# A change to a kernel

A Trainium2 kernel in raw Bass for eight cores. Each change is traced through the code before it is run; then its result is given, and at the end why.

## The inputs

From the reference program:

~~~python
kernel_name = 'mk_conv_preact_d2_conv_nhwc256_80073b'
_drawn_inputs = setup_inputs
def setup_inputs(seed: int = 0):
    np.random.seed(seed)
    _w = jnp.asarray
    def _rec_inputs():
        import jax
        import jax.numpy as jnp
        _gk = jax.random.key(seed)
        x = -0.000125 + 0.9999 * jax.random.normal(jax.random.fold_in(_gk, 1), (8, 128, 128, 256), jnp.float32)
        return x
    x = _rec_inputs()
    def _L0_conv_setup():
        import jax, jax.numpy as jnp
        import numpy as np
        B, H, W, C = (8, 128, 128, 256)
        key = jax.random.key(seed)
        k1, k2 = jax.random.split(key)
        x = jax.random.normal(k1, (B, H, W, C), dtype=jnp.float32)
        gamma = jax.random.normal(k2, (), dtype=jnp.float32)
        return {'x': x, 'gamma': gamma}
    _L0_conv_all = _L0_conv_setup()
    _L0_conv_in = {k: v for k, v in _L0_conv_all.items() if k in ('gamma', )}
    del _L0_conv_all
    def _L1_conv_setup():
        import jax, jax.numpy as jnp
        import numpy as np
        B, H, W, C = (32, 64, 64, 256)
        CROP = 48
        ITER_N = 5
        def _conv2d_same(y, w, b):
            out = jax.lax.conv_general_dilated(y, w, window_strides=(1, 1), padding='SAME', dimension_numbers=('NHWC', 'HWIO', 'NHWC'))
            return out + b
        key = jax.random.key(seed)
        k0, k1, k2 = jax.random.split(key, 3)
        x = jax.random.normal(k0, (B, H, W, C), dtype=jnp.float32)
        w1 = jax.random.normal(k1, (3, 3, C, C), dtype=jnp.float32) * 0.02
        b1 = jnp.zeros((C,), dtype=jnp.float32)
        w2 = jax.random.normal(k2, (3, 3, C, C), dtype=jnp.float32) * 0.02
        b2 = jnp.zeros((C,), dtype=jnp.float32)
        return {'x': x, 'w1': w1, 'b1': b1, 'w2': w2, 'b2': b2}
    _L1_conv_all = _L1_conv_setup()
    _L1_conv_in = {k: v for k, v in _L1_conv_all.items() if k in ('w1', 'b1', 'w2', 'b2', )}
    del _L1_conv_all
    return {
        "x": x,
        "L0_conv_gamma": _L0_conv_in["gamma"],
        "L1_conv_w1": _L1_conv_in["w1"],
        "L1_conv_b1": _L1_conv_in["b1"],
        "L1_conv_w2": _L1_conv_in["w2"],
        "L1_conv_b2": _L1_conv_in["b2"],
    }
def setup_inputs(seed=0):
    import zlib
    import numpy as np
    out = dict(_drawn_inputs(seed))
    spreads = {'L1_conv_b1': (0.0, 0.8), 'L1_conv_b2': (0.0, 0.3)}
    factors = {'L1_conv_w1': 200.0, 'L1_conv_w2': 8.0}
    for name, (base, spread) in spreads.items():
        noise = np.random.default_rng([zlib.crc32(name.encode()), seed]).standard_normal(out[name].shape)
        drawn = base * np.exp(spread * noise) if base else spread * noise
        out[name] = jnp.asarray(drawn.astype(out[name].dtype))
    for name, factor in factors.items():
        out[name] = (out[name] * factor).astype(out[name].dtype)
    return out
~~~

## The kernel

This version passes the check below. Parts that the changes do not touch are left out, as marked.

~~~python
import concourse.bass as bass
from concourse import mybir
from contextlib import ExitStack
f32 = mybir.dt.float32
f16 = mybir.dt.float16
ALU = mybir.AluOpType
ACT = mybir.ActivationFunctionType
AX = mybir.AxisListType
CORES = 8
H, W_, C = 128, 128, 256
N = H * W_
P = 128
KB = C // P
GN = C // 32
NG = C // GN
EPS = 1e-5
CROP = 48
CR0 = (H - CROP) // 2
M = CROP * CROP
NJ = M // C
MAXNEG = -3.0e38
NT = W_
CT = 8
AG = 4
GROUPS = NT // AG
HL = 4
KEEP = 8
CROP_CHUNKS = list(range(CR0 // CT, (CR0 + CROP) // CT))
OTHER_CHUNKS = [c for c in range(NT // CT) if c not in CROP_CHUNKS]
CHUNK_ORDER = OTHER_CHUNKS + CROP_CHUNKS
GROUP_ORDER = [c * (CT // AG) + i for c in CHUNK_ORDER for i in range(CT // AG)]
ALONE = (0, 1, 2, 3, GROUPS - 2, GROUPS - 1)
LOADS = [(GROUP_ORDER[g] * AG, AG if g in ALONE else CT) for g in range(GROUPS) if g in ALONE or g % 2 == 0]
LOAD_OF = [sum(i in ALONE or i % 2 == 0 for i in range(g + 1)) - 1 for g in range(GROUPS)]
KEPT = range(GROUPS - HL - KEEP, GROUPS - HL)
RING_PAIRS = [GROUP_ORDER[g] * (AG // 2) + i for g in range(GROUPS - HL, GROUPS) for i in range(AG // 2)]
OTHER_PAIRS = [c * (CT // 2) + i for c in OTHER_CHUNKS for i in range(CT // 2)]
CROP_PAIRS = [c * (CT // 2) + i for c in CROP_CHUNKS for i in range(CT // 2)]
T_PAIRS, STAGED_PAIRS = OTHER_PAIRS[:4], OTHER_PAIRS[4:]
STAGES = 4
DVE_SUMS = tuple(range(1, 30, 2))
PE_SUMS = tuple(g for g in range(GROUPS) if g not in DVE_SUMS)
FOLD_AFTER = GROUPS - 1
QUADRANT = 32
UNIT_ROWS = 9
UNITS = [(r, min(UNIT_ROWS, CROP - r)) for r in range(0, CROP, UNIT_ROWS)]
CROPMM = [(u, m) for u in range(len(UNITS)) for m in range(KB)]
CB = 3
HEADS_ACT = (0, 2, 4, 6, 8, 10)
TP_BANKS = ("TP0", "TP1")
GRAM_BANKS, CROP_BANKS, COV_BANKS = TP_BANKS + ("G0", "G1"), TP_BANKS + ("MAT",), TP_BANKS + ("ROW",)
MAX_BANKS = GRAM_BANKS + ("COL",)
ROOT_BANKS = TP_BANKS + ("ROW", "MAT")
CHAIN = [("asm", "RRRRRR", GRAM_BANKS), ("rank", "RRTT", MAX_BANKS), ("max", "TT", MAX_BANKS), ("sw", "E", TP_BANKS),
         ("crop1", "S", ()), ("crop3", "SE", CROP_BANKS), ("crop5", "S", ()), ("crop6", "E", CROP_BANKS), ("crop8", "S", ()),
         ("crop9", "E", CROP_BANKS), ("covs", "S" * 7, ()), ("cov", "E", TP_BANKS), ("casm", "EEE", COV_BANKS), ("norm", "SS", ROOT_BANKS)]
CHAIN += [(f"n{i}", "SSE" if i % 2 else "SSSE", ROOT_BANKS) for i in range(6)] + [(f"v{i}", "SSE", ROOT_BANKS) for i in range(4)]
CHAIN += [("w1", "EE", ROOT_BANKS), ("w2", "EE", ROOT_BANKS), ("gate", "EE", ROOT_BANKS)]
def steps_of(chain):
    n, plan, kinds = 0, {}, {"R": 0, "T": 0, "E": 0, "S": 0}
    for stage, kinds_here, _ in chain:
        plan[stage] = []
        for kind in kinds_here:
            plan[stage].append((n, kind, kinds[kind]))
            n, kinds[kind] = n + 1, kinds[kind] + 1
    assert [kinds[k] for k in "RTS"] == [len(RING_PAIRS), len(T_PAIRS), len(STAGED_PAIRS)], kinds
    return plan, kinds["E"]
STEPS, EARLY = steps_of(CHAIN)
ALL_STEPS = [step for stage, *_ in CHAIN for step in STEPS[stage]]
def banks_of(chain):
    used, bank_of, before = {}, [], []
    for stage, _, banks in chain:
        for n, kind, _ in STEPS[stage]:
            if kind == "S":
                bank_of.append(None)
                before.append(None)
                continue
            bank = min(banks, key=lambda b: used.get(b, -1))
            bank_of.append(bank)
            before.append(used.get(bank))
            used[bank] = n
    return bank_of, before
BANK_OF, BANK_BEFORE = banks_of(CHAIN)
LAST_R, LAST_T = (max(i for stage in ("asm", "rank", "max") for _, k, i in STEPS[stage] if k == kind) for kind in "RT")
EARLY_PAIRS = (T_PAIRS + CROP_PAIRS)[:EARLY]
LATE_PAIRS = (T_PAIRS + CROP_PAIRS)[EARLY:] + STAGED_PAIRS
WARM_UP = 24
OBANKS = 6
DVE_EARLY = 12
POOL_EARLY = EARLY - DVE_EARLY
LATE_STORES = [2] * ((len(LATE_PAIRS) - 2) // 2) + [1, 1]
def filling(**steps):
    def fill(stage):
        for n, kind, i in STEPS[stage]:
            if kind in steps:
                steps[kind](n, i)
    return fill
def build(nc, x, gamma, w1, b1, w2, b2, out):
# ... lines 99 to 102 left out
    with ctx:
        def sb(name, shape, dt=f32):
            return ctx.enter_context(nc.sbuf_tensor(name, shape, dt))
        def sem(name):
            return ctx.enter_context(nc.semaphore(name))
# ... lines 108 to 112 left out
        stage = kept[:, 0:STAGES * AG * 2 * C].rearrange("p (s q t c) -> p s q t c", s=STAGES, q=AG // 2, t=2)
        taken = [STAGES * AG * C]
        def over(n):
            words = kept[:, :].bitcast(f32)[:, taken[0]:taken[0] + n]
            taken[0] += n
            assert taken[0] <= KEEP * AG * C
            return words
        ghl = parts[:, :].rearrange("p (k j a c) -> p k j a c", k=KB, j=NJ, a=2)
        accp, accd = sb("accp", [P, AG * C]), sb("accd", [P, AG * C])
        e0, e1 = sb("e0", [P, 2 * C]), sb("e1", [P, 3 * P])
        dgm = sb("dgm", [P, KB, 2, P])
        ident, onesf = sb("ident", [P, P]), sb("onesf", [P, P])
        ident16 = sb("ident16", [P, P], f16)
        ident2 = sb("ident2", [P, 2, P])
        ones16, share = sb("ones16", [P, QUADRANT], f16), sb("share", [P, P])
        i15 = sb("i15", [P, KB, C])
        mask = sb("mask", [P, KB, NG])
        nhalf, half = sb("nhalf", [P, KB]), sb("half", [P, 1])
        vecol = sb("vecol", [P, KB])
        w1c, w2c = (over(KB * C).rearrange("p (k c) -> p k c", k=KB) for _ in range(2))
        b1c, b2c = sb("b1c", [P, KB]), sb("b2c", [P, KB])
        gam = sb("gam", [P, 1])
        gst, gst1 = sb("gst", [P, 2, NG]), sb("gst1", [P, 2, NG])
        sqm, ve = sb("sqm", [P, NG]), sb("ve", [P, NG])
        dgr = sb("dgr", [P, KB, P])
        nm_row, s_row, ns_row = sb("nm_row", [P, C]), over(C), over(C)
        bz_row, beta, unused = sb("bz_row", [P, C]), over(C), sb("unused", [P, C])
        alpha = over(C)
        c0 = sb("c0", [P, NG])
        picks = sb("picks", [P, 2, KB, NG])
        mcol, nmcol, shcol, r0col = (sb(n, [P, KB]) for n in ("mcol", "nmcol", "shcol", "r0col"))
        scol, mwcol, qcol, alphacol = (sb(n, [P, KB]) for n in ("scol", "mwcol", "qcol", "alphacol"))
        mx, nmx, den = sb("mx", [P, KB]), sb("nmx", [P, KB]), sb("den", [P, KB])
        rden, acol = sb("rden", [P, KB]), sb("acol", [P, KB])
        ycol, bzcol, r1col, nb1 = (sb(n, [P, KB]) for n in ("ycol", "bzcol", "r1col", "nb1"))
        stat = sb("stat", [P, 2, KB, P])
        Wm, wsp, wf = sb("Wm", [P, KB, C]), sb("wsp", [P, KB, 2, C], f16), sb("wf", [P, KB, 2, C], f16)
        scores_v, V_v, Q_v = (sb(n, [P, KB, C + 1]) for n in ("scores", "V", "Q"))
        scores, V, Q = (m[:, :, 0:C] for m in (scores_v, V_v, Q_v))
        Sc, dgW = (sb(n, [P, KB, C]) for n in ("Sc", "dgW"))
# ... lines 153 to 161 left out
        def bank(name):
            return ctx.enter_context(nc.psum_tensor(name, [P, 2 * C], f32))
        G0, G1, ROW, MAT, COL, X0 = (bank(n) for n in ("G0", "G1", "ROW", "MAT", "COL", "X0"))
        TP = [bank(f"TP{i}") for i in range(2)]
# ... lines 166 to 170 left out
        C_H, C_Z, C_TR, C_V = 0, 2, 4, 8
# ... lines 172 to 179 left out
        link_sem = sem("dve_link")
# ... lines 181 to 183 left out
        o_done, late_done = sem("o_done"), sem("late_done")
        stored_late, stored_early = sem("stored_late"), sem("stored_early")
        turned_kept = sem("turned_kept")
        turned = [sem(f"turned{i}") for i in range(STAGES)]
        sh_done, sl_done = sem("sh_done"), sem("sl_done")
        early_ps, early_done = sem("early_ps"), sem("early_done")
        scaled_pool, shifted_pool = sem("scaled_pool"), sem("shifted_pool")
        scaled_dve, shifted_dve = sem("scaled_dve"), sem("shifted_dve")
        e = {n: sem("e_" + n) for n in (
            "gsum_done gsum_read fold_d psum_done psum_read sums gram e0 e1 u0 u1 dgm diag ve r0 dgr0 r0row S Sc stat expo den W wsph wsp SW shw shw_read mw Q "
            "qrow ve1 r1 nb1 srow_ps cov c0e c1e cu0 cu1 td tr_ps itr trm sq covS cent A T0 y h1ps hb z zb ez dga alpha q wfh "
            "wf beta").split()}
        block = ctx.enter_context(nc.Block())
        def groups(row):
            return row.rearrange("p (g d) -> p g d", d=GN)
        def spread(cols):
            return cols.rearrange("p (g a) -> p g a", a=1).broadcast_to([P, NG, GN])
        def diag_blocks(k):
            blocks = (e0, e1)[k][:, :].rearrange("p (b c) -> p b c", c=P)
            return blocks[:, 1:3, :] if k else blocks[:, 0:3:2, :]
        def both_rows(row):
            return row[:, :].rearrange("p (a c) -> p a c", a=1).broadcast_to([P, 2, C])
        def split_x(q):
            both = xs[:, 2 * q:2 * q + 2, :].bitcast(f16)
            return both[:, :, 0:C], both[:, :, C:2 * C]
        def ns_bank(i, product, m, columns):
            return ns_ring[(2 * (2 * i + product) + m) % 3][:, 0:columns]
        def part(k, a):
            return xs[:, :, :].bitcast(f16)[:, :, (2 * a + k) * P:(2 * a + k + 1) * P]
        def half_of(g):
            return keep[:, g - KEPT[0]] if g in KEPT else hl[:, g % HL]
        def ring_before(g):
            return g - HL - KEEP if g >= KEPT[-1] else g - HL
        def staged(i):
            return stage[:, (i // 2) % STAGES, i % 2]
        def group_x(g):
            t0 = GROUP_ORDER[g] * AG
            return xs[:, t0:t0 + AG, :]
        @block.sync
        def _(sp):
# ... lines 224 to 237 left out
            sp.dma_start(b1c[:, :], b1.rearrange("(k p) -> p k", p=P),
                         allow_slow_non_contiguous=True).then_inc(small_in, 16)
            sp.dma_start(b2c[:, :], b2.rearrange("(k p) -> p k", p=P),
                         allow_slow_non_contiguous=True).then_inc(small_in, 16)
            for s in range(len(STAGED_PAIRS) // 2):
                t0 = 2 * STAGED_PAIRS[2 * s]
                sp.wait_ge(sl_done, 2 * s + 2)
                sp.dma_start_transpose(xs[:, t0:t0 + AG, :].bitcast(f16).rearrange("p t (b h) -> p (t b) h", h=P),
                                       stage[:, s % STAGES].rearrange("p q t c -> p (q t c)")).then_inc(turned[s % STAGES], 16)
            done = 0
            for n in LATE_STORES:
# ... lines 249 to 251 left out
                sp.dma_start(out_rows[:, t0:t0 + 2 * n, :], xs[:, t0:t0 + 2 * n, :]).then_inc(stored_late, 16)
            sp.wait_ge(stored_late, 16 * len(LATE_STORES))
            sp.wait_ge(stored_early, 16 * (EARLY // 2))
        @block.gpsimd
        def _(pool):
            g = nc.gpsimd
            g.memset(ident[:, :], 0.0)
            g.memset(ones16[:, :], 1.0)
            g.memset(share[:, :], 1.0 / QUADRANT)
            g.memset(onesf[:, :], 1.0)
            g.memset(mask[:, :, :], 1.0)
            g.memset(nhalf[:, :], -0.5)
            g.memset(half[:, :], 0.5).then_inc(pool_const, 1)
            pool.wait_ge(pool_const, 1)
            g.affine_select(out=ident[:, :], in_=ident[:, :], compare_op=ALU.not_equal, fill=1.0, base=0,
                            pattern=[[-1, P]], channel_multiplier=1).then_inc(pool_const, 1)
            g.affine_select(out=mask[:, :, :], in_=mask[:, :, :], compare_op=ALU.is_ge, fill=0.0, base=0,
                            pattern=[[P, KB], [-GN, NG]], channel_multiplier=1).then_inc(pool_const, 1)
            pool.wait_ge(pool_const, 3)
            g.affine_select(out=mask[:, :, :], in_=mask[:, :, :], compare_op=ALU.is_ge, fill=0.0, base=GN - 1,
                            pattern=[[-P, KB], [GN, NG]], channel_multiplier=-1).then_inc(pool_const, 1)
            pool.wait_ge(e["ve"], 1)
            g.tensor_tensor(r0col[:, :], vecol[:, :], nhalf[:, :], ALU.pow).then_inc(e["r0"], 1)
            pool.wait_ge(e["wsph"], 1)
            g.tensor_tensor(wsp[:, :, 1, :], Wm[:, :, :], wsp[:, :, 0, :], ALU.subtract).then_inc(e["wsp"], 1)
            pool.wait_ge(e["ve1"], 1)
            g.tensor_tensor(r1col[:, :], vecol[:, :], nhalf[:, :], ALU.pow).then_inc(e["r1"], 1)
# ... lines 279 to 293 left out
        def _(act):
            copy = lambda o, i: nc.scalar.activation(o, i, ACT.Copy)
            def t_step(n, i):
                q = OTHER_PAIRS[i]
                act.wait_ge(t_done, i + 1)
                copy(split_x(q)[0], step_banks[BANK_OF[n]][:, :].rearrange("p (t c) -> p t c", t=2)).then_inc(hT_done, 1)
            def e_step(n, i):
                q = EARLY_PAIRS[i]
                act.wait_ge(early_ps, i + 1)
                copy(xs[:, 2 * q:2 * q + 2, :], step_banks[BANK_OF[n]][:, :].rearrange("p (t c) -> p t c", t=2)).then_inc(early_done, 1)
            def r_step(n, i):
                t0 = 2 * RING_PAIRS[i]
                act.wait_ge(r_done, i + 1)
                copy(xs[:, t0:t0 + 2, :].bitcast(f16),
                     step_banks[BANK_OF[n]][:, :].bitcast(f16).rearrange("p (t c) -> p t c", t=2)).then_inc(r_copied, 1)
            def s_step(n, i):
                t0 = 2 * STAGED_PAIRS[i]
                if i // 2 >= STAGES:
                    act.wait_ge(turned[(i // 2) % STAGES], 16 * (i // 2 // STAGES))
                copy(staged(i)[:, :, 0:C], xs[:, t0:t0 + 2, :]).then_inc(sh_done, 1)
            fill = filling(R=r_step, T=t_step, E=e_step, S=s_step)
            def fill_after_unit(i):
                if f"crop{i}" in STEPS:
                    fill(f"crop{i}")
            for gr in range(GROUPS):
                act.wait_ge(x_in[LOAD_OF[gr]], 16)
                if gr >= HL and gr not in KEPT:
                    act.wait_ge(gram_read, ring_before(gr) + 1)
                copy(half_of(gr)[:, :, 0:C], group_x(gr)).then_inc(h_done, 1)
            act.wait_ge(e["psum_done"], 1)
            copy(accp[:, 0:2 * C], ROW[:, :]).then_inc(e["psum_read"], 1)
            act.wait_ge(e["gram"], 1)
            copy(e0[:, :], G0[:, :]).then_inc(e["e0"], 1)
            act.wait_ge(l_done, GROUPS)
            act.wait_ge(e["fold_d"], 1)
            fill("asm")
            act.wait_ge(e["expo"], 1)
            for k in range(KB):
                last = nc.scalar.activation(V[:, k, :], scores[:, k, :], ACT.Exp, bias=nmx[:, k:k + 1],
                                            scale=r0col[:, k:k + 1], accum_out=den[:, k:k + 1])
            last.then_inc(e["den"], 1)
            fill("rank")
            fill("max")
            fill("sw")
            act.wait_ge(e["nb1"], 1)
            for i, (u, m) in enumerate(CROPMM):
                row, rows = UNITS[u]
                n, c_0, cn = rows * CROP, row * CROP // NJ, rows * CROP // NJ
                act.wait_ge(crop_ps, i + 1)
                if i >= CB:
                    act.wait_ge(gl_done, i - CB + 1)
                nc.scalar.activation(g32[:, i % CB, 0:n].rearrange("p (h w) -> p h w", h=rows),
                                     crop_banks[i % CB][:, 0:n].rearrange("p (w h) -> p h w", h=rows), ACT.Identity,
                                     bias=nb1[:, m:m + 1], scale=r1col[:, m:m + 1]).then_inc(g32_done, 1)
                if i in HEADS_ACT:
                    act.wait_ge(g32_done, i + 1)
                    copy(ghl[:, m, :, 0, c_0:c_0 + cn],
                         g32[:, i % CB, 0:n].rearrange("p (c j) -> p j c", j=NJ)).then_inc(gh_done, 1)
                fill_after_unit(i)
            act.wait_ge(e["gsum_done"], 1)
            copy(accp[:, 0:2 * C], ROW[:, :]).then_inc(e["gsum_read"], 1)
            fill("covs")
            act.wait_ge(e["cov"], 1)
            copy(e0[:, :], G0[:, :]).then_inc(e["c0e"], 1)
            fill("cov")
            act.wait_ge(e["cent"], 1)
            act.wait_ge(e["itr"], 1)
            for k in range(KB):
                nc.scalar.activation(A[:, k, :], Sc[:, k, :], ACT.Identity, scale=itr[:, 0:1],
# ... lines 363 to 365 left out
            for i, P_next in enumerate((P1m, P2m, P3m)):
                act.wait_ge(mat_ps, 4 * i + 1)
                if i:
                    act.wait_ge(column_moved, i)
                copy(Q_v[:, 0, :], ns_bank(i, 0, 0, C + 1)).then_inc(mat_act, 1)
                fill(f"n{2 * i}")
                for m in range(KB):
                    act.wait_ge(mat_ps, 4 * i + 3 + m)
                    copy(P_next[:, m, :], ns_bank(i, 1, m, C)).then_inc(mat_act, 1)
                fill(f"n{2 * i + 1}")
            for st in ("v0", "v1", "v2", "v3", "w1"):
                fill(st)
            act.wait_ge(e["zb"], 1)
            nc.scalar.activation(qcol[:, :], qcol[:, :], ACT.Exp, scale=-1.0).then_inc(e["ez"], 1)
            fill("w2")
            act.wait_ge(e["wfh"], 1)
            copy(wf[:, :, 0, :], V[:, :, :]).then_inc(e["wf"], 1)
            fill("gate")
            for i in range(0, POOL_EARLY, 2):
                act.wait_ge(shifted_pool, i + 2)
                t0 = 2 * EARLY_PAIRS[i]
                act.dma_start(out_rows[:, t0:t0 + 4, :], xs[:, t0:t0 + 4, :]).then_inc(stored_early, 16)
                if i < DVE_EARLY:
                    act.wait_ge(shifted_dve, i + 2)
                    t0 = 2 * EARLY_PAIRS[POOL_EARLY + i]
                    act.dma_start(out_rows[:, t0:t0 + 4, :], xs[:, t0:t0 + 4, :]).then_inc(stored_early, 16)
        @block.vector
        def _(dve):
# ... lines 394 to 396 left out
            def link(ins):
                links[0] += 1
                ins.then_inc(link_sem, 1)
                dve.wait_ge(link_sem, links[0])
            def t_step(n, i):
                h, l = split_x(T_PAIRS[i])
                dve.wait_ge(hT_done, i + 1)
                tt(l, step_banks[BANK_OF[n]][:, :].rearrange("p (t c) -> p t c", t=2), h, ALU.subtract).then_inc(lT_done, 1)
            def s_step(n, i):
                t0 = 2 * STAGED_PAIRS[i]
                dve.wait_ge(sh_done, i + 1)
                tt(staged(i)[:, :, C:2 * C], xs[:, t0:t0 + 2, :], staged(i)[:, :, 0:C], ALU.subtract).then_inc(sl_done, 1)
            fill = filling(T=t_step, S=s_step)
            def fill_after_unit(i):
                if f"crop{i}" in STEPS:
                    fill(f"crop{i}")
            def column(dst, per_group):
                pick = picks[:, turn[0]]
                turn[0] = 1 - turn[0]
                link(tt(pick, mask[:, :, :],
                        per_group.rearrange("p (a g) -> p a g", a=1).broadcast_to([P, KB, NG]), ALU.mult))
                return v.reduce_sum(dst, pick, AX.X)
            def row_to_column(col, row):
                return [v.tensor_tensor_reduce(out=unused[:, k * P:(k + 1) * P], in0=row[:, k * P:(k + 1) * P], in1=ident[:, :],
                                               scale=1.0, scalar=0.0, op0=ALU.mult, op1=ALU.add, accum_out=col[:, k:k + 1])
                        for k in range(KB)]
            def pieces(product, names):
                e0_in, e1_in, sum0, sum1 = names
                dve.wait_ge(e[product], 1)
                cp(e1[:, :].rearrange("p (b c) -> p b c", c=P)[:, 0:3:2, :],
                   G1[:, P:3 * P].rearrange("p (b c) -> p b c", c=P)).then_inc(e[e1_in], 1)
                dve.wait_ge(e[e1_in], 1)
                tt(e1[:, P:2 * P], G1[:, 0:P], e1[:, 2 * P:3 * P], ALU.add).then_inc(e[sum1], 1)
                dve.wait_ge(e[e0_in], 1)
                tt(e0[:, 0:C], e0[:, 0:C], e0[:, C:2 * C], ALU.add).then_inc(e[sum0], 1)
                dve.wait_ge(e[sum0], 1)
                dve.wait_ge(e[sum1], 1)
            def whole():
                for k, piece in enumerate((e0, e1)):
                    last = tt(Sc[:, k, :], piece[:, 0:C], halves[k][:, 0:C], ALU.add)
                return last
            v.memset(accd[:, :], 0.0).then_inc(accd_done, 1)
            v.memset(i15[:, :, :], 0.0)
            link(v.memset(dgW[:, :, :], 0.0))
# ... lines 441 to 447 left out
            for gr in range(GROUPS):
# ... lines 449 to 453 left out
                if gr in DVE_SUMS:
                    dve.wait_ge(x_in[LOAD_OF[gr]], 16)
                    dve.wait_ge(accd_done, DVE_SUMS.index(gr) + 1)
                    acc = accd[:, :].rearrange("p (t c) -> p t c", t=AG)
                    tt(acc, acc, x_g, ALU.add).then_inc(accd_done, 1)
                if gr == FOLD_AFTER:
                    dve.wait_ge(accd_done, len(DVE_SUMS) + 1)
                    link(tt(accd[:, 0:2 * C], accd[:, 0:2 * C], accd[:, 2 * C:4 * C], ALU.add))
                    tt(accd[:, 0:C], accd[:, 0:C], accd[:, C:2 * C], ALU.add).then_inc(e["fold_d"], 1)
            pieces("gram", ("e0", "e1", "u0", "u1"))
            for k in range(KB):
                tt(dgm[:, k], diag_blocks(k), ident2[:, :, :], ALU.mult).then_inc(e["dgm"], 1)
            dve.wait_ge(e["S"], 1)
            link(whole())
            dve.wait_ge(e["sums"], 1)
            v.reduce_sum(gst[:, 0, :], groups(ROW[:, 0:C]), AX.X)
            for last in row_to_column(scol, ROW[:, 0:C]):
                link(last)
            dve.wait_ge(e["diag"], 1)
            link(v.reduce_sum(gst[:, 1, :], groups(COL[:, C:2 * C]), AX.X))
            link(ts(gst[:, :, :], gst[:, :, :], 1.0 / (GN * N), None, ALU.mult))
            mean = gst[:, 0, :]
            link(tt(sqm[:, :], mean, mean, ALU.mult))
            link(stt(out=ve[:, :], in0=gst[:, 1, :], scalar=EPS, in1=sqm[:, :], op0=ALU.add, op1=ALU.subtract))
            column(vecol[:, :], ve[:, :]).then_inc(e["ve"], 1)
            ts(groups(nm_row[:, :]), spread(mean), -1.0, None, ALU.mult)
            link(column(mcol[:, :], mean))
            ts(nmcol[:, :], mcol[:, :], -1.0, None, ALU.mult)
            link(stt(out=shcol[:, :], in0=mcol[:, :], scalar=-float(N), in1=scol[:, :], op0=ALU.mult, op1=ALU.add))
            dve.wait_ge(e["r0"], 1)
            for k in range(KB):
                last = ts(dgr[:, k, :], ident[:, :], r0col[:, k:k + 1], None, ALU.mult)
            last.then_inc(e["dgr0"], 1)
            for k in range(KB):
                last = stt(out=Sc[:, k, :], in0=nm_row[:, :], scalar=shcol[:, k:k + 1], in1=Sc[:, k, :], op0=ALU.mult, op1=ALU.add)
            link(last)
            for k in range(KB):
                last = stt(out=Sc[:, k, :], in0=ROW[:, 0:C], scalar=nmcol[:, k:k + 1], in1=Sc[:, k, :], op0=ALU.mult,
                           op1=ALU.add)
            last.then_inc(e["Sc"], 1)
            dve.wait_ge(e["r0row"], 1)
            dve.wait_ge(e["Sc"], 1)
            for k in range(KB):
                last = v.tensor_tensor_reduce(out=scores[:, k, :], in0=Sc[:, k, :], in1=MAT[:, 0:C], scale=1.0, scalar=MAXNEG,
                                              op0=ALU.mult, op1=ALU.max, accum_out=mx[:, k:k + 1])
            link(last)
            stt(out=nmx[:, :], in0=mx[:, :], scalar=-1.0, in1=r0col[:, :], op0=ALU.mult, op1=ALU.mult).then_inc(e["expo"], 1)
            for a, col in enumerate((mcol, shcol)):
                last = tt(stat[:, a], onesf[:, :].rearrange("p (a c) -> p a c", a=1).broadcast_to([P, KB, P]),
                          col[:, :].rearrange("p (n a) -> p n a", a=1).broadcast_to([P, KB, P]), ALU.mult)
            last.then_inc(e["stat"], 1)
            for k in range(KB):
                last = stt(out=dgW[:, k, k * P:(k + 1) * P], in0=ident[:, :], scalar=r0col[:, k:k + 1], in1=ident[:, :],
                           op0=ALU.mult, op1=ALU.add)
            link(last)
            dve.wait_ge(e["den"], 1)
            link(v.reciprocal(rden[:, :], den[:, :]))
            dve.wait_ge(gamma_in, 16)
# ... lines 512 to 516 left out
            dve.wait_ge(e["W"], 1)
            cp(wsp[:, :, 0, :], Wm[:, :, :]).then_inc(e["wsph"], 1)
            fill("rank")
            dve.wait_ge(e["SW"], 1)
            for k in range(KB):
                last = tt(Q[:, k, :], halves[k][:, 0:C], Wm[:, k, :], ALU.mult)
            last.then_inc(e["Q"], 1)
            dve.wait_ge(e["shw"], 1)
            v.reduce_sum(gst1[:, 0, :], groups(ROW[:, C:2 * C]), AX.X).then_inc(e["shw_read"], 1)
            fill("max")
            dve.wait_ge(e["qrow"], 1)
            link(v.reduce_sum(gst1[:, 1, :], groups(MAT[:, 0:C]), AX.X))
            link(ts(gst1[:, :, :], gst1[:, :, :], 1.0 / (GN * N), None, ALU.mult))
            ymean = gst1[:, 0, :]
            link(tt(sqm[:, :], ymean, ymean, ALU.mult))
            link(stt(out=ve[:, :], in0=gst1[:, 1, :], scalar=EPS, in1=sqm[:, :], op0=ALU.add, op1=ALU.subtract))
            column(vecol[:, :], ve[:, :]).then_inc(e["ve1"], 1)
            link(column(ycol[:, :], ymean))
            dve.wait_ge(e["mw"], 1)
            for last in row_to_column(mwcol, ROW[:, 0:C]):
                link(last)
            link(stt(out=bzcol[:, :], in0=mwcol[:, :], scalar=-1.0, in1=ycol[:, :], op0=ALU.mult, op1=ALU.subtract))
# ... lines 539 to 541 left out
            link(tt(c0[:, :], ymean, mean, ALU.add))
            dve.wait_ge(r_done, len(RING_PAIRS))
            for i, (u, m) in enumerate(CROPMM):
                row, rows = UNITS[u]
# ... lines 546 to 550 left out
                else:
                    link(cp(ghl[:, m, :, 0, c_0:c_0 + cn], g))
                tt(ghl[:, m, :, 1, c_0:c_0 + cn], g, ghl[:, m, :, 0, c_0:c_0 + cn], ALU.subtract).then_inc(gl_done, 1)
                fill_after_unit(i)
            fill("covs")
# ... lines 556 to 575 left out
            v.reciprocal(itr[:, 0:1], tr[:, 0:1]).then_inc(e["itr"], 1)
            ts(trm[:, 0:1], tr[:, 0:1], 1.0 / M, None, ALU.mult).then_inc(e["trm"], 1)
            for k in range(KB):
                dve.wait_ge(e["A"], k + 1)
# ... lines 580 to 583 left out
            def vector_in(make):
                mv[0] += 1
                dve.wait_ge(mv_ps, mv[0])
                make(COL[:, C_V + KB * mv[0]:C_V + KB * (mv[0] + 1)]).then_inc(mv_in, 1)
            def plain(dst):
                return lambda ps: cp(vec[:, dst, :], ps)
            def by_t(dst, src):
                def make(ps):
                    link(ts(hid[:, 0, :], src, 1.5, None, ALU.mult))
                    return stt(out=vec[:, dst, :], in0=ps, scalar=-0.5, in1=hid[:, 0, :], op0=ALU.mult, op1=ALU.add)
                return make
# ... lines 595 to 621 left out
            dve.wait_ge(e["sq"], 1)
            ts(vec[:, 0, :], vec[:, 8, :], sq[:, 0:1], 1.0 / C, ALU.mult, ALU.mult).then_inc(e["y"], 1)
            fill("v3")
            dve.wait_ge(e["h1ps"], 1)
            dve.wait_ge(small_in, 2 * 16)
            link(tt(hid[:, 0, :], COL[:, C_H:C_H + KB], b1c[:, :], ALU.add))
            ts(hid[:, 1, :], hid[:, 0, :], 0.0, None, ALU.max).then_inc(e["hb"], 1)
            fill("w1")
            dve.wait_ge(e["z"], 1)
            tt(qcol[:, :], COL[:, C_Z:C_Z + KB], b2c[:, :], ALU.add).then_inc(e["zb"], 1)
            dve.wait_ge(e["ez"], 1)
            link(ts(qcol[:, :], qcol[:, :], 1.0, None, ALU.add))
# ... lines 634 to 651 left out
            for i, q in enumerate(LATE_PAIRS):
                pair, step = POOL_EARLY + i // 4 * 2 + i % 2, i % 4 // 2
                if pair < EARLY:
                    dst = xs[:, 2 * EARLY_PAIRS[pair]:2 * EARLY_PAIRS[pair] + 2, :]
                    if step == 0:
                        tt(dst, dst, both_rows(COL[:, C:2 * C]), ALU.mult).then_inc(scaled_dve, 1)
                    else:
                        dve.wait_ge(scaled_dve, pair - POOL_EARLY + 1)
                        tt(dst, dst, both_rows(COL[:, 0:C]), ALU.add).then_inc(shifted_dve, 1)
                dve.wait_ge(o_done, i + 1)
                tt(xs[:, 2 * q:2 * q + 2, :], obanks[i % OBANKS][:, :].rearrange("p (t c) -> p t c", t=2),
                   both_rows(beta), ALU.add).then_inc(late_done, 1)
        @block.tensor
        def _(pe):
            mm = nc.tensor.matmul
            def free_bank(n):
                before = BANK_BEFORE[n]
                if before is not None:
                    _, kind, i = ALL_STEPS[before]
                    pe.wait_ge(dict(R=r_copied, T=lT_done, E=early_done)[kind], i + 1)
            def t_step(n, i):
                q = T_PAIRS[i]
                free_bank(n)
                for t in range(2):
                    for k in range(KB):
                        last = nc.tensor.transpose(step_banks[BANK_OF[n]][:, (KB * t + k) * P:(KB * t + k + 1) * P],
                                                   xs[:, 2 * q + t, k * P:(k + 1) * P], ident[:, :])
                last.then_inc(t_done, 1)
            def r_step(n, i):
                gr, j = GROUPS - HL + i // (AG // 2), i % (AG // 2)
                free_bank(n)
                ps = step_banks[BANK_OF[n]][:, :].bitcast(f16)
                for b in range(8):
                    last = nc.tensor.transpose(ps[:, b * P:(b + 1) * P],
                                               hl[:, gr % HL, 2 * j + b // 4, (b % 4) * P:(b % 4 + 1) * P], ident16[:, :])
                last.then_inc(r_done, 1)
            def product(ps, q, w):
                terms = [(a, k, b) for k in range(KB) for a, b in ((0, 0), (0, 1), (1, 0))]
                for t in range(2):
                    for j, (a, k, b) in enumerate(terms):
                        last = mm(ps[:, t * C:(t + 1) * C], part(k, a)[:, 2 * q + t, :], w[:, k, b, :],
                                  start=(j == 0), stop=(j + 1 == len(terms)))
                return last
            def e_step(n, i):
                free_bank(n)
                if i < len(T_PAIRS):
                    pe.wait_ge(lT_done, i + 1)
                product(step_banks[BANK_OF[n]], EARLY_PAIRS[i], wsp).then_inc(early_ps, 1)
            fill = filling(R=r_step, T=t_step, E=e_step)
            def fill_after_unit(i):
                if f"crop{i}" in STEPS:
                    fill(f"crop{i}")
            def mat(ps, lhs, rhs, ready=lambda k: None):
                for k in range(KB):
                    ready(k)
                    last = [mm(ps[m], lhs[:, k, m * P:(m + 1) * P], rhs[:, k, :], start=(k == 0), stop=(k == KB - 1))
                            for m in range(KB)]
                return last
            def matvec(col, lhs, rhs, n=KB):
                for m in range(KB):
                    for k in range(n):
                        last = mm(COL[:, col + m:col + m + 1], lhs[:, k, m * P:(m + 1) * P], rhs(k), start=(k == 0),
                                  stop=(k == n - 1))
                return last
            def row_of(ps, lhs, rhs):
                for k in range(KB):
                    last = mm(ps, lhs(k), rhs(k), start=(k == 0), stop=(k == KB - 1))
                return last
            def transposed_pieces(names):
                e0_in, e1_in, sum0 = names
                top, low = halves
                tr = nc.tensor.transpose
                pe.wait_ge(e[e1_in], 1)
                tr(top[:, P:C], e1[:, 0:P], ident[:, :])
                tr(low[:, P:C], e1[:, 2 * P:3 * P], ident[:, :])
                pe.wait_ge(e[e0_in], 1)
                tr(top[:, 0:P], e0[:, C:C + P], ident[:, :])
                pe.wait_ge(e[sum0], 1)
                return tr(low[:, 0:P], e0[:, P:C], ident[:, :])
            def row_from_diagonal(ready, ps, done):
                pe.wait_ge(e[ready], 1)
                for k in range(KB):
                    last = mm(ps[:, k * P:(k + 1) * P], onesf[:, :], dgr[:, k, :], start=True, stop=True)
                last.then_inc(e[done], 1)
# ... lines 736 to 739 left out
            for gr in range(GROUPS):
                pe.wait_ge(l_done, gr + 1)
                if gr in PE_SUMS:
# ... lines 743 to 745 left out
                    if gr == PE_SUMS[-1]:
                        last.then_inc(e["psum_done"], 1)
                for t in range(AG):
                    h = half_of(gr)[:, t, :]
                    io = dict(start=(gr == 0 and t == 0), stop=(gr == GROUPS - 1 and t == AG - 1))
                    mm(G0[:, :], h[:, 0:P], h, **io)
                    last = mm(G1[:, 0:3 * P], h[:, P:C], h[:, P:2 * C], **io)
                last.then_inc(gram_read if gr + 1 < GROUPS else e["gram"], 1)
            pe.wait_ge(e["fold_d"], 1)
            pe.wait_ge(e["psum_read"], 1)
            mm(ROW[:, 0:C], onesf[:, :], accd[:, 0:C], start=True, stop=False)
            mm(ROW[:, 0:C], share[:, :], accp[:, 0:C], start=False, stop=False)
            mm(ROW[:, 0:C], share[:, :], accp[:, C:2 * C], start=False, stop=True).then_inc(e["sums"], 1)
            transposed_pieces(("e0", "e1", "u0")).then_inc(e["S"], 1)
            pe.wait_ge(e["dgm"], 2)
            for k in range(KB):
                for a in range(2):
                    last = mm(COL[:, C + k * P:C + (k + 1) * P], onesf[:, :], dgm[:, k, a, :], start=(a == 0), stop=(a == 1))
            last.then_inc(e["diag"], 1)
            fill("asm")
            row_from_diagonal("dgr0", MAT[:, 0:C], "r0row")
            fill("rank")
            fill("max")
            pe.wait_ge(e["W"], 1)
            pe.wait_ge(e["Sc"], 1)
            mat([ps[:, 0:C] for ps in halves], Sc, Wm)[1].then_inc(e["SW"], 1)
            pe.wait_ge(e["stat"], 1)
            row_of(ROW[:, C:2 * C], lambda k: stat[:, 1, k, :], lambda k: Wm[:, k, :]).then_inc(e["shw"], 1)
            def crop_product(i):
                u, m = CROPMM[i]
                row, rows = UNITS[u]
                ps = crop_banks[i % CB][:, 0:rows * CROP].rearrange("p (w h) -> p w h", h=rows)
                if i >= CB:
                    pe.wait_ge(g32_done, i - CB + 1)
                terms = [(k, w, a) for k in range(KB) for w, a in ((0, 0), (1, 0), (0, 1))]
                for j, (k, w, a) in enumerate(terms):
                    src = part(k, a)[:, CR0:CR0 + CROP, CR0 + row:CR0 + row + rows]
                    last = mm(ps, wsp[:, k, w, m * P:(m + 1) * P], src, start=(j == 0), stop=(j + 1 == len(terms)))
                last.then_inc(crop_ps, 1)
            pe.wait_ge(e["wsp"], 1)
            fill("sw")
            pe.wait_ge(e["Q"], 1)
            row_of(MAT[:, 0:C], lambda k: onesf[:, :], lambda k: Q[:, k, :]).then_inc(e["qrow"], 1)
            pe.wait_ge(turned_kept, 16 * KEEP)
            pe.wait_ge(r_copied, len(RING_PAIRS))
            crop_product(0)
            pe.wait_ge(r_copied, LAST_R + 1)
            pe.wait_ge(lT_done, LAST_T + 1)
            pe.wait_ge(e["shw_read"], 1)
            row_of(ROW[:, 0:C], lambda k: stat[:, 0, k, :], lambda k: Wm[:, k, :]).then_inc(e["mw"], 1)
            for i in range(1, len(CROPMM)):
                crop_product(i)
                fill_after_unit(i)
            pe.wait_ge(gl_done, len(CROPMM))
            for i in range(NJ * KB):
                j, k = divmod(i, KB)
                last = mm(ROW[QUADRANT * (i % 4):QUADRANT * (i % 4 + 1), :], ones16[:, :],
                          ghl[:, k, j, :, :].rearrange("p a c -> p (a c)"), start=(i < 4), stop=(i + 4 >= NJ * KB))
            last.then_inc(e["gsum_done"], 1)
            for i in range(NJ * KB):
                j, k = divmod(i, KB)
# ... lines 807 to 810 left out
                if i == 5:
                    pe.wait_ge(e["gsum_read"], 1)
                    mm(ROW[:, 0:C], share[:, :], accp[:, 0:C], start=True, stop=False)
                    mm(ROW[:, 0:C], share[:, :], accp[:, C:2 * C], start=False, stop=True).then_inc(e["srow_ps"], 1)
            last.then_inc(e["cov"], 1)
            fill("cov")
            transposed_pieces(("c0e", "c1e", "cu0")).then_inc(e["covS"], 1)
            pe.wait_ge(e["td"], 1)
            mm(COL[:, C_TR:C_TR + 2], onesf[:, :], td[:, :], start=True, stop=True).then_inc(e["tr_ps"], 1)
            fill("casm")
            pe.wait_ge(e["cent"], 1)
            fill("norm")
            mv = [0]
            def vector(matrix, v):
                if mv[0]:
                    pe.wait_ge(mv_in, mv[0])
                mv[0] += 1
                matvec(C_V + KB * mv[0], matrix, v).then_inc(mv_ps, 1)
            def column(i):
                return lambda k: vec[:, i, k:k + 1]
            for i, (P_now, T_now) in enumerate(((A_v, T0m), (scores_v, T1m), (V_v, T2m))):
                def operands(k):
                    if i == 0:
                        pe.wait_ge(e["A"], k + 1)
                        pe.wait_ge(e["T0"], k + 1)
                    else:
                        pe.wait_ge(mat_act, 3 * i - 1 + k)
                        pe.wait_ge(mat_dve, 3 * i - 1 + k)
                def b_ready(k):
                    pe.wait_ge((mat_act, mat_dve)[k], 3 * i + 1)
# ... lines 841 to 861 left out
            pe.wait_ge(e["hb"], 1)
            matvec(C_Z, w2c, lambda k: hid[:, 1, k:k + 1]).then_inc(e["z"], 1)
            fill("w2")
            row_from_diagonal("dga", COL[:, C:2 * C], "alpha")
# ... lines 866 to 876 left out
_INS = ["x", "L0_conv_gamma", "L1_conv_w1", "L1_conv_b1", "L1_conv_w2", "L1_conv_b2"]
def kernel(**inputs):
# ... lines 879 to 884 left out
    for name in _INS:
# ... lines 886 to 890 left out
        args.append(nc.dram_tensor(f"in_{name}", shape, _mybir.dt.from_np(a.dtype), kind="ExternalInput").ap())
    args.append(nc.dram_tensor("out_0", (1, H, W_, C), f32, kind="ExternalOutput").ap())
# ... lines 893 to 897 left out
~~~

## The check

Each version is built for the chip and then run in the instruction-level simulator with its race detector on. The run must end, and the outputs must be finite and agree with the reference within bounds. A version can fail by a data race, a semaphore race, a deadlock, NaN or inf, wrong values, a read of memory that it has not written, or a refusal by the build. The simulator fills memory that was never written with NaN and refuses most reads of bytes that still belong to an earlier tile.

## Change 1, to the kernel above

~~~diff
--- before.py
+++ after.py
@@ -51,7 +51,7 @@
 GRAM_BANKS, CROP_BANKS, COV_BANKS = TP_BANKS + ("G0", "G1"), TP_BANKS + ("MAT",), TP_BANKS + ("ROW",)
 MAX_BANKS = GRAM_BANKS + ("COL",)
 ROOT_BANKS = TP_BANKS + ("ROW", "MAT")
-CHAIN = [("asm", "RRRRRR", GRAM_BANKS), ("rank", "RRTT", MAX_BANKS), ("max", "TT", MAX_BANKS), ("sw", "E", TP_BANKS),
+CHAIN = [("asm", "RRR", GRAM_BANKS), ("asm2", "RRR", GRAM_BANKS), ("rank", "RRTT", MAX_BANKS), ("max", "TT", MAX_BANKS), ("sw", "E", TP_BANKS),
          ("crop1", "S", ()), ("crop3", "SE", CROP_BANKS), ("crop5", "S", ()), ("crop6", "E", CROP_BANKS), ("crop8", "S", ()),
          ("crop9", "E", CROP_BANKS), ("covs", "S" * 7, ()), ("cov", "E", TP_BANKS), ("casm", "EEE", COV_BANKS), ("norm", "SS", ROOT_BANKS)]
 CHAIN += [(f"n{i}", "SSE" if i % 2 else "SSSE", ROOT_BANKS) for i in range(6)] + [(f"v{i}", "SSE", ROOT_BANKS) for i in range(4)]
@@ -81,7 +81,7 @@
             used[bank] = n
     return bank_of, before
 BANK_OF, BANK_BEFORE = banks_of(CHAIN)
-LAST_R, LAST_T = (max(i for stage in ("asm", "rank", "max") for _, k, i in STEPS[stage] if k == kind) for kind in "RT")
+LAST_R, LAST_T = (max(i for stage in ("asm", "asm2", "rank", "max") for _, k, i in STEPS[stage] if k == kind) for kind in "RT")
 EARLY_PAIRS = (T_PAIRS + CROP_PAIRS)[:EARLY]
 LATE_PAIRS = (T_PAIRS + CROP_PAIRS)[EARLY:] + STAGED_PAIRS
 WARM_UP = 24
@@ -125,6 +125,7 @@
         ident16 = sb("ident16", [P, P], f16)
         ident2 = sb("ident2", [P, 2, P])
         ones16, share = sb("ones16", [P, QUADRANT], f16), sb("share", [P, P])
+        group_inv, share_inv = sb("group_inv", [P, P]), sb("share_inv", [P, P])
         i15 = sb("i15", [P, KB, C])
         mask = sb("mask", [P, KB, NG])
         nhalf, half = sb("nhalf", [P, KB]), sb("half", [P, 1])
@@ -135,12 +136,12 @@
         gst, gst1 = sb("gst", [P, 2, NG]), sb("gst1", [P, 2, NG])
         sqm, ve = sb("sqm", [P, NG]), sb("ve", [P, NG])
         dgr = sb("dgr", [P, KB, P])
-        nm_row, s_row, ns_row = sb("nm_row", [P, C]), over(C), over(C)
+        s_row, ns_row = over(C), over(C)
         bz_row, beta, unused = sb("bz_row", [P, C]), over(C), sb("unused", [P, C])
         alpha = over(C)
         c0 = sb("c0", [P, NG])
         picks = sb("picks", [P, 2, KB, NG])
-        mcol, nmcol, shcol, r0col = (sb(n, [P, KB]) for n in ("mcol", "nmcol", "shcol", "r0col"))
+        mcol, nmcol, shcol, nshcol, r0col = (sb(n, [P, KB]) for n in ("mcol", "nmcol", "shcol", "nshcol", "r0col"))
         scol, mwcol, qcol, alphacol = (sb(n, [P, KB]) for n in ("scol", "mwcol", "qcol", "alphacol"))
         mx, nmx, den = sb("mx", [P, KB]), sb("nmx", [P, KB]), sb("den", [P, KB])
         rden, acol = sb("rden", [P, KB]), sb("acol", [P, KB])
@@ -190,7 +191,7 @@
         scaled_pool, shifted_pool = sem("scaled_pool"), sem("shifted_pool")
         scaled_dve, shifted_dve = sem("scaled_dve"), sem("shifted_dve")
         e = {n: sem("e_" + n) for n in (
-            "gsum_done gsum_read fold_d psum_done psum_read sums gram e0 e1 u0 u1 dgm diag ve r0 dgr0 r0row S Sc stat expo den W wsph wsp SW shw shw_read mw Q "
+            "scol gsum_done gsum_read fold_d psum_done psum_read sums gram e0 e1 u0 u1 dgm diag ve r0 dgr0 r0row S Sc stat expo den W wsph wsp SW shw shw_read mw Q "
             "qrow ve1 r1 nb1 srow_ps cov c0e c1e cu0 cu1 td tr_ps itr trm sq covS cent A T0 y h1ps hb z zb ez dga alpha q wfh "
             "wf beta").split()}
         block = ctx.enter_context(nc.Block())
@@ -258,6 +259,8 @@
             g.memset(ident[:, :], 0.0)
             g.memset(ones16[:, :], 1.0)
             g.memset(share[:, :], 1.0 / QUADRANT)
+            g.memset(group_inv[:, :], 1.0 / (GN * N))
+            g.memset(share_inv[:, :], 1.0 / (GN * N * QUADRANT))
             g.memset(onesf[:, :], 1.0)
             g.memset(mask[:, :, :], 1.0)
             g.memset(nhalf[:, :], -0.5)
@@ -327,6 +330,11 @@
             act.wait_ge(l_done, GROUPS)
             act.wait_ge(e["fold_d"], 1)
             fill("asm")
+            act.wait_ge(e["r0"], 1)
+            for k in range(KB):
+                last = nc.scalar.activation(dgr[:, k, :], ident[:, :], ACT.Identity, scale=r0col[:, k:k + 1])
+            last.then_inc(e["dgr0"], 1)
+            fill("asm2")
             act.wait_ge(e["expo"], 1)
             for k in range(KB):
                 last = nc.scalar.activation(V[:, k, :], scores[:, k, :], ACT.Exp, bias=nmx[:, k:k + 1],
@@ -467,25 +475,20 @@
             link(whole())
             dve.wait_ge(e["sums"], 1)
             v.reduce_sum(gst[:, 0, :], groups(ROW[:, 0:C]), AX.X)
-            for last in row_to_column(scol, ROW[:, 0:C]):
-                link(last)
             dve.wait_ge(e["diag"], 1)
             link(v.reduce_sum(gst[:, 1, :], groups(COL[:, C:2 * C]), AX.X))
-            link(ts(gst[:, :, :], gst[:, :, :], 1.0 / (GN * N), None, ALU.mult))
             mean = gst[:, 0, :]
             link(tt(sqm[:, :], mean, mean, ALU.mult))
             link(stt(out=ve[:, :], in0=gst[:, 1, :], scalar=EPS, in1=sqm[:, :], op0=ALU.add, op1=ALU.subtract))
             column(vecol[:, :], ve[:, :]).then_inc(e["ve"], 1)
-            ts(groups(nm_row[:, :]), spread(mean), -1.0, None, ALU.mult)
             link(column(mcol[:, :], mean))
-            ts(nmcol[:, :], mcol[:, :], -1.0, None, ALU.mult)
-            link(stt(out=shcol[:, :], in0=mcol[:, :], scalar=-float(N), in1=scol[:, :], op0=ALU.mult, op1=ALU.add))
-            dve.wait_ge(e["r0"], 1)
-            for k in range(KB):
-                last = ts(dgr[:, k, :], ident[:, :], r0col[:, k:k + 1], None, ALU.mult)
-            last.then_inc(e["dgr0"], 1)
-            for k in range(KB):
-                last = stt(out=Sc[:, k, :], in0=nm_row[:, :], scalar=shcol[:, k:k + 1], in1=Sc[:, k, :], op0=ALU.mult, op1=ALU.add)
+            ts(nmcol[:, :], mcol[:, :], -float(GN * N), None, ALU.mult)
+            dve.wait_ge(e["scol"], 1)
+            link(stt(out=shcol[:, :], in0=mcol[:, :], scalar=-1.0 / GN, in1=COL[:, C_Z:C_Z + KB], op0=ALU.mult, op1=ALU.add))
+            link(ts(nshcol[:, :], shcol[:, :], -float(GN * N), None, ALU.mult))
+            for k in range(KB):
+                last = stt(out=groups(Sc[:, k, :]), in0=spread(mean), scalar=nshcol[:, k:k + 1], in1=groups(Sc[:, k, :]),
+                           op0=ALU.mult, op1=ALU.add)
             link(last)
             for k in range(KB):
                 last = stt(out=Sc[:, k, :], in0=ROW[:, 0:C], scalar=nmcol[:, k:k + 1], in1=Sc[:, k, :], op0=ALU.mult,
@@ -497,6 +500,7 @@
                 last = v.tensor_tensor_reduce(out=scores[:, k, :], in0=Sc[:, k, :], in1=MAT[:, 0:C], scale=1.0, scalar=MAXNEG,
                                               op0=ALU.mult, op1=ALU.max, accum_out=mx[:, k:k + 1])
             link(last)
+            dve.wait_ge(e["r0"], 1)
             stt(out=nmx[:, :], in0=mx[:, :], scalar=-1.0, in1=r0col[:, :], op0=ALU.mult, op1=ALU.mult).then_inc(e["expo"], 1)
             for a, col in enumerate((mcol, shcol)):
                 last = tt(stat[:, a], onesf[:, :].rearrange("p (a c) -> p a c", a=1).broadcast_to([P, KB, P]),
@@ -526,7 +530,6 @@
             fill("max")
             dve.wait_ge(e["qrow"], 1)
             link(v.reduce_sum(gst1[:, 1, :], groups(MAT[:, 0:C]), AX.X))
-            link(ts(gst1[:, :, :], gst1[:, :, :], 1.0 / (GN * N), None, ALU.mult))
             ymean = gst1[:, 0, :]
             link(tt(sqm[:, :], ymean, ymean, ALU.mult))
             link(stt(out=ve[:, :], in0=gst1[:, 1, :], scalar=EPS, in1=sqm[:, :], op0=ALU.add, op1=ALU.subtract))
@@ -753,16 +756,23 @@
                 last.then_inc(gram_read if gr + 1 < GROUPS else e["gram"], 1)
             pe.wait_ge(e["fold_d"], 1)
             pe.wait_ge(e["psum_read"], 1)
-            mm(ROW[:, 0:C], onesf[:, :], accd[:, 0:C], start=True, stop=False)
-            mm(ROW[:, 0:C], share[:, :], accp[:, 0:C], start=False, stop=False)
-            mm(ROW[:, 0:C], share[:, :], accp[:, C:2 * C], start=False, stop=True).then_inc(e["sums"], 1)
+            mm(ROW[:, 0:C], group_inv[:, :], accd[:, 0:C], start=True, stop=False)
+            mm(ROW[:, 0:C], share_inv[:, :], accp[:, 0:C], start=False, stop=False)
+            mm(ROW[:, 0:C], share_inv[:, :], accp[:, C:2 * C], start=False, stop=True).then_inc(e["sums"], 1)
             transposed_pieces(("e0", "e1", "u0")).then_inc(e["S"], 1)
             pe.wait_ge(e["dgm"], 2)
             for k in range(KB):
                 for a in range(2):
-                    last = mm(COL[:, C + k * P:C + (k + 1) * P], onesf[:, :], dgm[:, k, a, :], start=(a == 0), stop=(a == 1))
+                    last = mm(COL[:, C + k * P:C + (k + 1) * P], group_inv[:, :], dgm[:, k, a, :], start=(a == 0), stop=(a == 1))
             last.then_inc(e["diag"], 1)
+            for m in range(KB):
+                terms = [(accd, 0, group_inv), (accp, 0, share_inv), (accp, C, share_inv)]
+                for j, (acc, c_0, weight) in enumerate(terms):
+                    last = mm(COL[:, C_Z + m:C_Z + m + 1], acc[:, c_0 + m * P:c_0 + (m + 1) * P], weight[:, 0:1], start=(j == 0),
+                              stop=(j + 1 == len(terms)))
+            last.then_inc(e["scol"], 1)
             fill("asm")
+            fill("asm2")
             row_from_diagonal("dgr0", MAT[:, 0:C], "r0row")
             fill("rank")
             fill("max")
@@ -785,7 +795,7 @@
             pe.wait_ge(e["wsp"], 1)
             fill("sw")
             pe.wait_ge(e["Q"], 1)
-            row_of(MAT[:, 0:C], lambda k: onesf[:, :], lambda k: Q[:, k, :]).then_inc(e["qrow"], 1)
+            row_of(MAT[:, 0:C], lambda k: group_inv[:, :], lambda k: Q[:, k, :]).then_inc(e["qrow"], 1)
             pe.wait_ge(turned_kept, 16 * KEEP)
             pe.wait_ge(r_copied, len(RING_PAIRS))
             crop_product(0)
~~~

### Trace

1. Hunks in order.
 - CHAIN: stage "asm" (six R) is split into "asm" and "asm2" (three R each). LAST_R/LAST_T also look at "asm2".
 - SBUF: `group_inv`, `share_inv` are added ([P,P] f32, 512 bytes per partition each), and `nshcol`; `nm_row` is removed (1 KiB per partition).
 - Semaphore `e["scol"]` is added.
 - Pool: two memsets are added before that of `half`.
 - ACT: waits r0, builds `dgr`, increments dgr0, then `fill("asm2")`.
 - DVE: `row_to_column(scol, ...)`, the gst scaling, nm_row and the dgr build go; `shcol` now reads `COL[:, C_Z:C_Z + KB]`; the r0 wait moves to just before `nmx`; the gst1 scaling goes.
 - PE: sums, diag and qrow use scaled weights; six matmuls go into `COL[:, 2:4]`; `fill("asm2")` is added.

2. CHAIN by hand. n=0..2 take TP0, TP1, G0; n=3..5 take G1, TP0, TP1, exactly as with one six-step stage, since both use GRAM_BANKS. LAST_R covers R indices 0..7. The assert of eight R, four T and the S count is unchanged. Closed.

3. Space: +1024 bytes for the two weights, +8 for nshcol, −1024 for nm_row. Growth is negligible.

4. Initial values of the weights. Both memsets precede `g.memset(half[:, :], 0.5).then_inc(pool_const, 1)`, in the same place as that of `onesf`. The PE's wait on pool_const is in left-out lines; the increments at 2 and 3 come behind Pool's own wait on the half memset. Nothing printed shows a gap here.

5. Arithmetic. ROW now holds S/(GN·N). Group sums give the mean directly, and diag gives the mean square directly. `nmcol` = −mcol·GN·N, so ROW·nmcol = −S·mcol, the old term. COL holds scol/(GN·N); subtracting mcol/GN gives (scol − N·mcol)/(GN·N), the old shcol over GN·N. `nshcol` multiplies back by −GN·N, so mean·nshcol equals the old nm_row·shcol. `stat` carries the scaled shcol, so the shw row arrives scaled, and qrow is scaled by group_inv; dropping the gst1 scaling matches both. Values agree on the intended order.

6. DVE chain. `gst[:, 0, :]` is written without a link, but the following reduce into gst[:,1] is linked, and VectorE is strict FIFO, so its completion covers the earlier one. mcol is linked before nmcol and shcol; shcol is linked before nshcol; nshcol is linked before the Sc update. nmcol is covered by the later links. `r0col` is read at nmx after the moved wait, and dgW follows it. In `groups(Sc[:, k, :])` and `spread(mean)` the shapes agree at [P, 32, 8], since GN = 8 and NG = 32.

7. Could ACT's r0 wait deadlock? r0 needs ve, which needs sums, S and diag; PE issues these before `fill("asm")`. PE asm2 step n=4 needs r_copied ≥ 1 (TP0's user n=0), which ACT supplies in asm, before its r0 wait; n=5 needs r_copied ≥ 2, likewise. No cycle.

8. COL at the new matmuls. PE runs `last.then_inc(e["diag"], 1)` and then, with no wait between, `mm(COL[:, C_Z + m:C_Z + m + 1], ...)` six times. DVE does `dve.wait_ge(e["diag"], 1)` and then reads `COL[:, C:2 * C]`. Does anything hold PE back until that read ends? The printed lines have no wait on a DVE semaphore between. COL is [P, 512] f32, so 2 KiB: one bank. The columns are disjoint (2..3 against 256..511), but the Trainium skill's PSUM page states that a TensorE write and a VectorE read in one bank × quadrant collide even at disjoint columns. All four quadrants are shared. This is a PSUM bank conflict, and the wait on diag itself makes the overlap likely. The printed code guards the same shape of hazard elsewhere: `pe.wait_ge(e["shw_read"], 1)` stands between a DVE read of ROW[:, C:2C] and a PE write of ROW[:, 0:C].

9. Who next overwrites COL after scol? MAX_BANKS adds COL to the ring at "rank". After n=0..5, the last users are TP0:4, TP1:5, G0:2, G1:3, COL:−1. So `min` picks COL for n=6, the first R of "rank", with BANK_BEFORE None; `free_bank` waits for nothing. Eight f16 transposes of 128 columns fill 2048 bytes, the whole bank, columns 2..3 included.

10. Is DVE's read of `COL[:, C_Z:C_Z + KB]` ordered before that write? PE reaches it after `row_from_diagonal("dgr0", ...)`. dgr0 now comes from ACT after r0, r0 comes from Pool after ve, and DVE increments ve before column(mcol), nmcol and shcol. Thus dgr0 proves the diag read done, but says nothing about the shcol read. Before the change dgr0 came from DVE, after the old shcol; that wait went with the removed block, and the read of COL is new. The PE writes of n=6 and the DVE read of shcol touch the same bytes with no order in either direction. A second unordered pair, this one overlapping exactly.

11. Remaining places. The ROW read for Sc stays behind `pe.wait_ge(e["Sc"], 1)` before shw. The MAT write for r0row can now run before Sc is done; what `halves` names is in left-out lines, so whether whole()'s reads involve MAT is not settled here; ve follows the linked whole() in any case. accd and accp are only read in the scol matmuls; ACT overwrites accp at gsum_done, far later and ordered through PE. The ident read by ACT is finished Pool data, reached through r0. In the scol matmuls, start=True on each m clears the bank's bits, while the diag data is complete and the two m groups run one after another; no sum is lost.

12. Weighing. Arithmetic, space and waits hold, so no deadlock and no build refusal appear in the printed lines. Two COL hazards remain: the scol matmuls against DVE's diag read in one bank (step 8), met first, and the rank transposes against the shcol read (step 10). Neither has any ordering edge, so a race detector should report the first as soon as those instructions execute. The forecast is a data race on PSUM bank COL.

Verdict before the run: it fails with a data race (chance of passing: 6 in 100).

### Result

The version failed with a data race.

~~~text
PsumBankConflict: PSUM bank conflict (core 0): DVE READ(COL) and the earlier PE WRITE(COL) both use PSUM bank 4, partitions 0-31, and nothing orders them: the earlier instruction is PE instruction #365 and engine DVE is only synchronized with PE instructions through #359.
Prior Instruction I-1589 :  PE Matmult out=[dt.float32@COL_set+3:[[512, 128], [1, 1]]] in=[dt.float32@share_inv_set:[[128, 128], [1, 1]], dt.float32@accp_set+384:[[1024, 128], [1, 128]]] start_tensor_calc=False stop_tensor_calc=True tile_size=(128, 128) tile_position=(0, 0)  update:S[e_scol]++1
Current Instruction I-758 : DVE TensorReduce wait:S[e_diag]>=1 out=[dt.float32@gst_set+32:[[64, 128], [1, 32]]] in=[dt.float32@COL_set+256:[[512, 128], [8, 32], [1, 8]]] op=AluOpType.add axis=AxisListType.X  update:S[dve_link]++1
~~~

## Trying a fix

Step 8 found this fault: PE #365, the last scol matmul into COL, against DVE's I-758 read, ordered only through #359, the diag matmul. One count after both matmul groups is needed. Step 10's second COL pair needs PE to wait for `Sc` before "rank".

~~~diff
--- before.py
+++ after.py
@@ -192,5 +192,5 @@
         scaled_dve, shifted_dve = sem("scaled_dve"), sem("shifted_dve")
         e = {n: sem("e_" + n) for n in (
-            "scol gsum_done gsum_read fold_d psum_done psum_read sums gram e0 e1 u0 u1 dgm diag ve r0 dgr0 r0row S Sc stat expo den W wsph wsp SW shw shw_read mw Q "
+            "gsum_done gsum_read fold_d psum_done psum_read sums gram e0 e1 u0 u1 dgm diag ve r0 dgr0 r0row S Sc stat expo den W wsph wsp SW shw shw_read mw Q "
             "qrow ve1 r1 nb1 srow_ps cov c0e c1e cu0 cu1 td tr_ps itr trm sq covS cent A T0 y h1ps hb z zb ez dga alpha q wfh "
             "wf beta").split()}
@@ -484,5 +484,4 @@
             link(column(mcol[:, :], mean))
             ts(nmcol[:, :], mcol[:, :], -float(GN * N), None, ALU.mult)
-            dve.wait_ge(e["scol"], 1)
             link(stt(out=shcol[:, :], in0=mcol[:, :], scalar=-1.0 / GN, in1=COL[:, C_Z:C_Z + KB], op0=ALU.mult, op1=ALU.add))
             link(ts(nshcol[:, :], shcol[:, :], -float(GN * N), None, ALU.mult))
@@ -765,5 +764,4 @@
                 for a in range(2):
                     last = mm(COL[:, C + k * P:C + (k + 1) * P], group_inv[:, :], dgm[:, k, a, :], start=(a == 0), stop=(a == 1))
-            last.then_inc(e["diag"], 1)
             for m in range(KB):
                 terms = [(accd, 0, group_inv), (accp, 0, share_inv), (accp, C, share_inv)]
@@ -771,8 +769,9 @@
                     last = mm(COL[:, C_Z + m:C_Z + m + 1], acc[:, c_0 + m * P:c_0 + (m + 1) * P], weight[:, 0:1], start=(j == 0),
                               stop=(j + 1 == len(terms)))
-            last.then_inc(e["scol"], 1)
+            last.then_inc(e["diag"], 1)
             fill("asm")
             fill("asm2")
             row_from_diagonal("dgr0", MAT[:, 0:C], "r0row")
+            pe.wait_ge(e["Sc"], 1)
             fill("rank")
             fill("max")
~~~

The `diag` count now follows all ten COL matmuls, so both DVE reads of COL come after them, and the rank transposes wait for `Sc`, which DVE raises after the shcol read. DVE reaches `Sc` on counts that PE gives earlier, so no cycle arises. The remaining risk is a conflict in left-out lines, such as a bank behind `halves` or the pool_const wait, or a tolerance miss from the rescaled sums. The scale factors are powers of two, so passing is likely. Chance of passing: 85 in 100.

The patched version passed the check.

The run confirms that the patched version passes, and it was not run on a chip. The single `diag` count cures the reported fault by placing the DVE read behind all ten COL matmuls. It is one cure, though the text before the run calls it needed: a PE wait, before the six new matmuls, on a count that DVE raises after its diagonal reduce would order that pair too. No run tested the `Sc` wait alone; it closes step 10's pair but also holds the rank transposes for the Sc updates, where a count after shcol would do.

## Why change 1 failed

The Trainium skill's PSUM page supplies the rule: a TensorE write and a VectorE read of one bank × quadrant collide even at disjoint columns. Before the change the PE's next write to COL after the diagonal sums was a rank transpose, behind `dgr0`, which DVE raised after its reduce of COL. Change 1 puts six matmuls into `COL[:, 2:4]` right behind the increment of `diag` that releases that reduce, and the PE waits for nothing between them.

A chip is open to harm too: the page measured such pairs raising `PSUM_COLLISION`, with wrong read data, when their streams overlap.

The trace in hindsight. The forecast was right, and step 8 decided it. Two remarks beside that argument are wrong, and neither changes the forecast. Step 10 says "that wait went", but the PE still waits on dgr0; what went is DVE as its source. Step 11 says that the r0row write to MAT can "now" run before Sc is done, but in the version before the change DVE also incremented dgr0 ahead of the Sc updates. Recounted: 512 f32 columns are 2 KiB, one bank; two m groups of three terms give six matmuls; n=6 takes COL with no earlier step of CHAIN on it. The second fault, of steps 9 and 10, was never reported by a run; it rests on the printed code, and the patched version orders it with the wait on `Sc`. Step 4 rested on the left-out PE wait on pool_const; the pass of the patched version shows that the check finds no fault there, but the printed lines do not show why.

To carry over. When new matmuls go into free columns of a PSUM bank, list every ScalarE or VectorE access to any column of that bank in the quadrants that the matmuls write, and find the wait that orders each; an increment that releases the reader does not hold back the PE's next write.
